# A change to a kernel

A Trainium2 kernel in raw Bass. Each change is traced through the code before it is run; then its result is given, and at the end why.

## The inputs

From the reference program:

~~~python
kernel_name = 'mk_decoder_preln_d2_seqx_r4_8cc0c0'
~~~

The reference program's inputs, by name, type and shape:

~~~text
x: float32 [8, 512, 256]
ctx_1024: float32 [8, 1024, 256]
L0_attn_A: float32 [64, 64]
L0_attn_dt_A: float32 []
L0_attn_B_w: float32 [64, 256]
L0_attn_B_b: float32 [64]
L0_attn_C_w: float32 [64, 256]
L0_attn_C_b: float32 [64]
L0_attn_D_w: float32 [256, 64]
L0_attn_D_b: float32 [256]
L0_attn_conv_w: float32 [256, 1, 3]
L0_attn_conv_b: float32 [256]
L0_attn_gate_w: float32 [512, 256]
L0_attn_gate_b: float32 [512]
L0_attn_ln_in_g: float32 [256]
L0_attn_ln_in_b: float32 [256]
L0_attn_ln_st_g: float32 [64]
L0_attn_ln_st_b: float32 [64]
L0_xattn_wq: float32 [256, 256]
L0_xattn_bq: float32 [256]
L0_xattn_wk: float32 [256, 256]
L0_xattn_bk: float32 [256]
L0_xattn_wv: float32 [256, 256]
L0_xattn_bv: float32 [256]
L0_xattn_wo: float32 [256, 256]
L0_xattn_bo: float32 [256]
L0_ffn_qweights: int32 [6, 256, 256]
L0_ffn_scales: float32 [6, 256, 16]
L0_ffn_biases: float32 [6, 256]
L0_ffn_lora_a: float32 [6, 32, 256]
L0_ffn_lora_b: float32 [6, 256, 32]
L0_ffn_ln_gamma: float32 [3, 256]
L0_ffn_ln_beta: float32 [3, 256]
L1_attn_qkv_w: float32 [768, 256]
L1_attn_qkv_b: float32 [768]
L1_attn_fc_w: float32 [256, 256]
L1_attn_fc_b: float32 [256]
L1_xattn_g1: float32 [256]
L1_xattn_b1: float32 [256]
L1_xattn_g2: float32 [256]
L1_xattn_b2: float32 [256]
L1_xattn_Wq: float32 [256, 1024]
L1_xattn_Wkv: float32 [256, 2048]
L1_xattn_Wout: float32 [1024, 256]
L1_ffn_w_gate: float32 [1024, 256]
L1_ffn_w_up: float32 [1024, 256]
L1_ffn_w_down: float32 [256, 1024]
~~~

## The kernel

This version passes the check below. Parts that the changes do not touch are left out, as marked.

~~~python
from contextlib import ExitStack
import concourse.bass as bass
from concourse import mybir
F32 = mybir.dt.float32
F32R = mybir.dt.float32r
BF16 = mybir.dt.bfloat16
I32 = mybir.dt.int32
ALU = mybir.AluOpType
ACT = mybir.ActivationFunctionType
AX = mybir.AxisListType
P = 128
B, T, D = 8, 512, 256
TC = 1024
NT = T // P
# ... lines 15 to 22 left out
DH = 16
GROUPS = 4
# ... lines 25 to 31 left out
XD = 64
XPAIRS = XH // 2
XK = TC + T
XT = XK // P
XC = XK // T
CT = TC // P
class Pools:
    def __init__(self, nc, ctx, tag):
        self.nc, self.ctx, self.tag = nc, ctx, tag
    def sb(self, name, shape, dt=F32):
        return self.ctx.enter_context(self.nc.sbuf_tensor(f"{self.tag}_{name}", shape, dt))
    def ps(self, name, shape, dt=F32):
        return self.ctx.enter_context(self.nc.psum_tensor(f"{self.tag}_{name}", shape, dt))
def sems(nc, ctx, tag, names):
    made = [nc.alloc_semaphore(f"{tag}_{n}") for n in names.split()]
    ctx.extend(made)
    return made
class NormBuffers:
# ... lines 50 to 56 left out
        self.rstd = pool.sb("rstd", [P, tiles])
# ... lines 58 to 70 left out
    def apply(self, dve, n, src, dst):
        dve.wait_ge(self.rstd_done, n + 1)
        for j in range(self.tiles):
            dve.tensor_scalar(dst(j), src(j), self.mv[:, j, 0:1], self.rstd[:, j:j + 1],
                              ALU.subtract, ALU.mult).then_inc(self.normed, 1)
# ... lines 76 to 102 left out
        pool_ = Pools(nc, ctx, "cw")
# ... lines 104 to 127 left out
def ssm_inputs(nc, io, g, semctx):
    with ExitStack() as ctx:
        pool_ = Pools(nc, ctx, "si")
# ... lines 131 to 144 left out
        xn = pool_.sb("xn", [P, NT, D])
# ... lines 146 to 156 left out
        shift = pool_.sb("shift", [P, CT])
        zeros = pool_.sb("zeros", [P, CT])
# ... lines 159 to 189 left out
        with nc.Block() as block:
# ... lines 191 to 361 left out
            def _(act):
                def norm_context(b):
                    act.wait_ge(shift_done, b + 1)
                    act.wait_ge(turned, 4 * b)
                    for j in range(CT):
                        act.activation(cn[:, j, :], raw[:, b % 2, j, :], ACT.Identity, bias=shift[:, j:j + 1],
                                       scale=cnorm.rstd[:, j:j + 1]).then_inc(cnorm.normed, 1)
                def pad(b):
# ... lines 370 to 372 left out
                    for c in range(KD):
                        act.activation(xpad[:, c, 1:T + 1], tp[:, c, :], ACT.Identity, bias=col("ln_in_b", c),
                                       scale=col("ln_in_g", c)).then_inc(xpad_done, 1)
                def keep_turned(b, r, c):
# ... lines 377 to 379 left out
                    act.activation(nf[:, r, c, :], t_ps[:, :], ACT.Identity, bias=col("xb1", c),
                                   scale=col("xg1", c)).then_inc(turn_kept, 1)
# ... lines 382 to 648 left out
        pool_ = Pools(nc, ctx, "sc")
# ... lines 650 to 940 left out
def ssm_outputs(nc, io, g, semctx):
    Y_STEPS = NT + 2
    HIGH_AFTER, LOW_AFTER = 2, 5
    with ExitStack() as ctx:
        pool_ = Pools(nc, ctx, "so")
# ... lines 946 to 964 left out
        x_done = sems(nc, semctx, "so", "x_even x_odd")
# ... lines 966 to 1092 left out
        pool_ = Pools(nc, ctx, tag)
# ... lines 1094 to 1183 left out
def attention_inputs(nc, io, g, semctx, tag, own_keys, wq, wk, wv, bq, bk, qstack, kstack, vaug, loads):
    KT = NT
    names = (wq, wk, wv) if own_keys else (wq,)
    with ExitStack() as ctx:
        pool_ = Pools(nc, ctx, tag)
# ... lines 1189 to 1196 left out
        xn = pool_.sb("xn", [P, NT, D])
# ... lines 1198 to 1200 left out
        norm = NormBuffers(nc, ctx, semctx, tag)
# ... lines 1202 to 1214 left out
        with nc.Block() as block:
# ... lines 1216 to 1341 left out
            def _(dve):
                def moments(b):
                    norm.moments(dve, b, lambda j: g.x[:, b * NT + j, :])
                def apply(b):
                    dve.wait_ge(xT_ready, b)
                    if own_keys and b:
                        dve.wait_ge(x_added, b)
                    norm.apply(dve, b, lambda j: g.x[:, b * NT + j, :], lambda j: xn[:, j, :])
# ... lines 1350 to 1394 left out
def attention(nc, io, g, semctx, tag, keys, loads, bo, bv, beside=None):
# ... lines 1396 to 1399 left out
    UNITS = B * GROUPS
# ... lines 1401 to 1406 left out
    scale = DH ** -0.5
# ... lines 1408 to 1447 left out
    with ExitStack() as ctx:
        pool_ = Pools(nc, ctx, tag)
# ... lines 1450 to 1456 left out
        on = pool_.sb("on", [P, NT, P])
        on_t = pool_.sb("on_t", [P, 2, KD, T])
        bv_wide = pool_.sb("bv_wide", [P, KD, P])
        bias = pool_.sb("bias", [P, D])
# ... lines 1461 to 1476 left out
        with nc.Block() as block:
# ... lines 1478 to 1601 left out
            def _(act):
# ... lines 1603 to 1611 left out
                def weight(unit, kt, h):
                    n = GH * (unit * KT + kt) + h
                    act.wait_ge(s_ready, n + 1)
                    act.activation(pr[:, 2 * (kt % 2) + h // 2, h % 2, :], s_ps[:, s_turns.bank("tile", n), :], ACT.Exp,
                                   scale=scale).then_inc(p_done, 1)
# ... lines 1617 to 1643 left out
            def _(dve):
# ... lines 1645 to 1659 left out
                def normalise(unit):
                    heads = m_ps[:, m_turns.bank("turn", unit), 0, :].rearrange("p (q h r) -> p q h r", q=NT, h=GH)
                    dve.wait_ge(turned, unit + 1)
                    dve.wait_ge(on_done, unit)
                    dve.reciprocal(inv[:, :, :], heads[:, :, :, DH]).then_inc(inv_done, 1)
                    dve.wait_ge(inv_done, unit + 1)
                    dve.wait_ge(back, unit // 2)
                    half = slice(64 * (unit % 2), 64 * (unit % 2) + 64)
                    dve.tensor_tensor(on[:, :, half].rearrange("p q (h d) -> p q h d", h=GH), heads[:, :, :, 0:DH],
                                      inv[:, :, :].unsqueeze(3).broadcast_to([P, NT, GH, DH]), ALU.mult).then_inc(on_done, 1)
                def add_output(n):
                    dve.wait_ge(proj_ready, n + 1)
                    dve.wait_ge(x_biased, n // NT + 1)
                    xj = g.x[:, n, :]
# ... lines 1674 to 1680 left out
                dve.tensor_tensor(bias[:, :], m_ps[:, m_turns.bank("bias", 0), 0, 0:D], g.row(bo), ALU.add).then_inc(bias_step, 1)
# ... lines 1682 to 1698 left out
FFN_BLOCKS = 3
# ... lines 1700 to 1704 left out
        pool_ = Pools(nc, ctx, "fw")
# ... lines 1706 to 1710 left out
        pool_ = Pools(nc, ctx, "fq")
# ... lines 1712 to 1737 left out
INNER = 1024
ROUND = 1.5 * 2.0 ** 23
QMAX = 127.0
class TernaryWeights:
# ... lines 1742 to 1744 left out
        pool_ = Pools(nc, ctx, "tw")
# ... lines 1746 to 1772 left out
    def on_gpsimd(self, pool):
# ... lines 1774 to 1776 left out
        for i in range(3):
# ... lines 1778 to 1781 left out
            for half in halves:
                pool.wait_ge(self.doubled, 2 * i + 2)
                pool.tensor_tensor(size[:, half], size[:, half], self.raw[:, i, half], ALU.subtract).then_inc(self.summed, 1)
# ... lines 1785 to 1798 left out
        pool.tensor_scalar(self.mean[:, :], self.spread[:, 0, :], 1.0 / (D * INNER), 1e-5, ALU.mult, ALU.max).then_inc(self.mean_done, 1)
        pool.wait_ge(self.inverted, 1)
        for i in range(3):
            for half in halves:
                raw = self.raw[:, i, half]
                pool.tensor_scalar(raw, raw, self.inverse[:, i:i + 1], ROUND, ALU.mult, ALU.add).then_inc(self.rounded, 1)
            for half in halves:
                raw = self.raw[:, i, half]
                pool.wait_ge(self.rounded, 4 * i + 2)
                pool.tensor_scalar(raw, raw, ROUND, -1.0, ALU.subtract, ALU.max).then_inc(self.rounded, 1)
# ... lines 1809 to 1814 left out
def lora_ffn(nc, io, g, semctx, weights):
# ... lines 1816 to 1819 left out
    with ExitStack() as ctx:
        pool_ = Pools(nc, ctx, "ff")
# ... lines 1822 to 1826 left out
        shift = pool_.sb("shift", [P, 2, NT])
        zeros = pool_.sb("zeros", [P, NT])
        xn = pool_.sb("xn", [P, 2, NT, D])
# ... lines 1830 to 1836 left out
        bias = pool_.sb("bias", [P, FFN_BLOCKS, D], F32R)
# ... lines 1838 to 1840 left out
        y_ps = [pool_.ps(f"y_ps{a}", [P, NT, D]) for a in range(2)]
# ... lines 1842 to 1844 left out
        (scaled_done, shift_done, xin_done) = sems(nc, semctx, "ffi", "scaled_done shift_done xin_done")
        (cleared, bias_high, bias_low, lora_ready, w_added, w_high, w_low, in_ready, hT_copied, ht_high, ht_low, y_ready,
         tp_ready, act_done, act_high, act_low, o_ready, h_done, back_ready, x_done) = sems(
# ... lines 1848 to 1857 left out
        with nc.Block() as block:
            @block.tensor
            def _(pe):
# ... lines 1861 to 1864 left out
                def tp_free(n):
# ... lines 1866 to 1869 left out
                    elif leaves_at(n - 1) is not None:
                        pe.wait_ge(x_done, n - BACK)
# ... lines 1872 to 1886 left out
                def first_linear(n):
# ... lines 1888 to 1895 left out
                    for j in range(NT):
# ... lines 1897 to 1903 left out
                        if j % 2:
                            last.then_inc(y_ready, 1)
# ... lines 1906 to 1921 left out
                def leave(b, n):
# ... lines 1923 to 1925 left out
                    else:
                        pe.wait_ge(x_done, b)
                    for j in range(NT):
                        for c in range(KD):
                            last = pe.transpose(back_ps[:, j, c * P:(c + 1) * P], hT[:, b, c, j * P:(j + 1) * P], g.ident[:, :])
# ... lines 1931 to 1945 left out
                for n in range(STEPS + 2):
# ... lines 1947 to 1952 left out
                    if enters_at(n) is not None:
                        pe.wait_ge(act_done, KD * (n + 1))
                        enter(enters_at(n))
                    if leaves_at(n) is not None:
# ... lines 1957 to 1960 left out
            def _(act):
                def weight_high(i):
                    act.wait_ge(w_added, i + 1)
                    act.activation(w_hi[:, i, :, :], w[:, i, :, :], ACT.Copy).then_inc(w_high, 1)
                def apply_in(b):
                    act.wait_ge(shift_done, b + 1)
                    if b >= 2:
                        act.wait_ge(in_ready, b - 1)
                    for j in range(NT):
                        act.activation(xin[:, b % 2, j, :], g.x[:, b * NT + j, :], ACT.Identity, bias=shift[:, b % 2, j:j + 1],
                                       scale=in_norms[b % 2].rstd[:, j:j + 1]).then_inc(xin_done, 1)
                def copy_in(b):
                    act.wait_ge(in_ready, b + 1)
                    if b < EARLY:
                        act.activation(ht_hi[:, b, :, :], tp[:, :, :], ACT.Copy).then_inc(ht_high, 1)
                    act.activation(hT[:, b, :, :], tp[:, :, :], ACT.Copy).then_inc(hT_copied, 1)
                def split_h(n):
# ... lines 1978 to 1982 left out
                    if n > 1:
                        act.wait_ge(y_ready, NT // 2 * (n - 1))
                    act.activation(ht_hi[:, par, :, :], hT[:, b, :, :], ACT.Copy).then_inc(ht_high, 1)
                def activate(n):
# ... lines 1987 to 1989 left out
                    for c in range(KD):
                        act.activation(act_t[:, c, :], tp[:, c, :], ACT.Gelu, bias=g.col(f"ffn_b{k}", c),
                                       scale=g.col(f"ffn_g{k}", c)).then_inc(act_done, 1)
# ... lines 1993 to 1995 left out
                    act.activation(act_hi[:, par, :, :], act_t[:, :, :], ACT.Copy).then_inc(act_high, 1)
                act.wait_ge(cleared, 3)
                act.activation(bias[0:1, :, :], g.rows[0:1, FFN_ROW:FFN_ROW + FFN_BLOCKS, :], ACT.Copy).then_inc(bias_high, 1)
                act.activation(bias_hi[32:33, :, :], g.rows[32:33, FFN_ROW:FFN_ROW + FFN_BLOCKS, :], ACT.Copy).then_inc(bias_high, 1)
# ... lines 2000 to 2011 left out
                for n in range(STEPS):
                    if enters_at(n) is None and n + 3 < STEPS:
                        split_h(n + 3)
                    activate(n)
                    if enters_at(n) is not None:
                        copy_in(enters_at(n))
                        split_h(n + 3)
                    if enters_at(n + 1) is not None:
# ... lines 2020 to 2023 left out
            def _(pool):
                def weight_low(i):
                    pool.wait_ge(w_high, i + 1)
                    pool.tensor_tensor(w_lo[:, i, :, :], w[:, i, :, :], w_hi[:, i, :, :].bitcast(F32), ALU.subtract).then_inc(w_low, 1)
                def split_h(n):
                    b, par = n % B, n % 2
                    pool.wait_ge(ht_high, n + 1)
                    pool.tensor_tensor(ht_lo[:, par, :, :], hT[:, b, :, :], ht_hi[:, par, :, :].bitcast(F32),
                                       ALU.subtract).then_inc(ht_low, 1)
                def in_norm(b):
                    norm = in_norms[b % 2]
                    if b >= 2:
                        pool.wait_ge(xin_done, NT * (b - 1))
                    norm.on_gpsimd(pool, b // 2, g)
                    pool.wait_ge(norm.rstd_done, b // 2 + 1)
                    pool.tensor_tensor(scaled[:, b % 2, :], norm.mv[:, :, 0], norm.rstd[:, :], ALU.mult).then_inc(scaled_done, 1)
                    pool.wait_ge(scaled_done, b + 1)
                    pool.tensor_tensor(shift[:, b % 2, :], zeros[:, :], scaled[:, b % 2, :], ALU.subtract).then_inc(shift_done, 1)
                def norm(n):
                    norms[n % 2].on_gpsimd(pool, n // 2, g)
                pool.memset(zeros[:, :], 0.0).then_inc(cleared, 1)
                pool.memset(bias[:, :, :].bitcast(F32), 0.0).then_inc(cleared, 1)
# ... lines 2046 to 2053 left out
                norm(0)
                in_norm(4)
                norm(1)
                split_h(2)
                in_norm(5)
                for n in range(STEPS):
                    if enters_at(n + 2) is not None:
                        in_norm(enters_at(n + 2))
                    if enters_at(n) is not None:
                        norm(n + 2)
                    if n + 3 < STEPS:
                        split_h(n + 3)
                    if enters_at(n) is None and n + 2 < STEPS:
                        norm(n + 2)
# ... lines 2068 to 2070 left out
            def _(dve):
# ... lines 2072 to 2074 left out
                def in_moments(b):
                    if b >= 2:
                        dve.wait_ge(shift_done, b - 1)
                    in_norms[b % 2].moments(dve, b // 2, lambda j: g.x[:, b * NT + j, :])
                def early_low(b):
                    dve.wait_ge(hT_copied, b + 1)
                    dve.tensor_tensor(ht_lo[:, b, :, :], tp[:, :, :], ht_hi[:, b, :, :].bitcast(F32), ALU.subtract).then_inc(ht_low, 1)
                def moments(n):
                    par = n % 2
                    for half in range(2):
                        dve.wait_ge(y_ready, NT // 2 * n + half + 1)
                        norms[par].some_stats(dve, lambda j: y_ps[par][:, j, :], (2 * half, 2 * half + 1))
                    norms[par].aggregate(dve, n // 2)
                def apply(n):
                    par = n % 2
                    if n > 1:
                        dve.wait_ge(tp_ready, n - 1)
                    norms[par].apply(dve, n // 2, lambda j: y_ps[par][:, j, :], lambda j: xn[:, par, j, :])
# ... lines 2093 to 2097 left out
                def low_act(n):
                    par = n % 2
                    dve.wait_ge(act_high, n + 1)
                    dve.tensor_tensor(act_lo[:, par, :, :], act_t[:, :, :], act_hi[:, par, :, :].bitcast(F32),
                                      ALU.subtract).then_inc(act_low, 1)
                def add_x(b):
                    dve.wait_ge(back_ready, b + 1)
                    xb = g.x[:, b * NT:(b + 1) * NT, :]
                    dve.tensor_tensor(xb, xb, back_ps, ALU.add).then_inc(x_done, 1)
# ... lines 2107 to 2109 left out
                dve.tensor_tensor(bias[32:33, :, :], g.rows[32:33, FFN_ROW:FFN_ROW + FFN_BLOCKS, :],
                                  bias_hi[32:33, :, :].bitcast(F32), ALU.subtract).then_inc(bias_low, 1)
# ... lines 2112 to 2125 left out
                apply(0)
                for n in range(STEPS + 2):
                    if 0 < n <= STEPS:
                        add_h(n - 1, 0)
                    if n + 1 < STEPS:
                        apply(n + 1)
# ... lines 2132 to 2135 left out
                    if leaves_at(n) is not None:
                        add_x(leaves_at(n))
                    if enters_at(n + 2) is not None:
# ... lines 2139 to 2141 left out
class LatentWeights:
    def __init__(self, nc, io, ctx):
        pool_ = Pools(nc, ctx, "lw")
# ... lines 2145 to 2180 left out
    def split_high(self, act):
        act.wait_ge(self.first_loaded, 16)
        act.activation(self.n_parts[:, 0, :, :], self.nT[:, :, :], ACT.Copy).then_inc(self.n_high, 1)
    def split_low(self, dve, b):
        dve.wait_ge(self.n_high, b + 1)
        dve.tensor_tensor(self.n_parts[:, 1, :, :], self.nT[:, :, :], self.n_parts[:, 0, :, :].bitcast(F32),
                          ALU.subtract).then_inc(self.n_low, 1)
def latent_inputs(nc, io, g, semctx, weights):
    with ExitStack() as ctx:
        pool_ = Pools(nc, ctx, "li")
        x1 = pool_.sb("x1", [P, NT, D])
        xn = pool_.sb("xn", [P, NT, D])
# ... lines 2193 to 2196 left out
        tp = pool_.ps("tp", [P, KD, T])
# ... lines 2198 to 2201 left out
        with nc.Block() as block:
# ... lines 2203 to 2221 left out
            def _(pe):
                pe.wait_ge(xv_loaded, 16)
                for b in range(B):
# ... lines 2225 to 2229 left out
                    for c in range(KD):
                        for j in range(NT):
                            last = pe.transpose(tp[:, c, j * P:(j + 1) * P], xn[:, j, c * P:(c + 1) * P], g.ident[:, :])
# ... lines 2233 to 2236 left out
            def _(act):
                for b in range(B):
# ... lines 2239 to 2244 left out
                    for c in range(KD):
                        act.activation(nT[:, par, c, :], tp[:, c, :], ACT.Identity, bias=g.col("xb2", c),
                                       scale=g.col("xg2", c)).then_inc(nT_done, 1)
# ... lines 2248 to 2259 left out
            def _(dve):
                def moments(b, it, par):
                    xnorm.moments(dve, b, lambda j: g.x[:, b * NT + j, :])
                def batch(b, par, it, has_next):
                    if b:
                        dve.wait_ge(xnorm2.normed, NT * b)
                    xnorm.apply(dve, b, lambda j: g.x[:, b * NT + j, :], lambda j: x1[:, j, :])
# ... lines 2267 to 2271 left out
                    xnorm2.apply(dve, b, lambda j: x1[:, j, :], lambda j: xn[:, j, :])
# ... lines 2273 to 2276 left out
def latent_attention(nc, io, g, semctx, weights):
    scale = XD ** -0.5
# ... lines 2279 to 2281 left out
    ROUNDS, LAG = XT // 2, 4
# ... lines 2283 to 2289 left out
    with ExitStack() as ctx:
        pool_ = Pools(nc, ctx, "la")
# ... lines 2292 to 2295 left out
        pr = pool_.sb("pr", [P, LAG, 2, T])
# ... lines 2297 to 2304 left out
        m_ps = pool_.ps("m_ps", [P, 2, T])
        s_ps = pool_.ps("s_ps", [P, 3, T])
        o_ps = pool_.ps("o_ps", [P, T])
        misc = pool_.ps("misc", [P, 2, T])
# ... lines 2309 to 2314 left out
        (n_loaded, cleared, proj_ready, high_done, low_done, v_done, m_ready, m_reduced, neg_done, negT_ready,
         dup_done, shift_done, s_ready, p_done, pv_done, acc_done, ot_done, den_ready, den_kept, den_turned, rden_done, out_ready, x_done) = sems(
            nc, semctx, "la", "n_loaded cleared proj_ready high_done low_done v_done m_ready m_reduced neg_done negT_ready "
            "dup_done shift_done s_ready p_done pv_done acc_done ot_done den_ready den_kept den_turned rden_done out_ready x_done")
# ... lines 2319 to 2332 left out
        with nc.Block() as block:
# ... lines 2334 to 2373 left out
            def _(pe):
# ... lines 2375 to 2402 left out
                def max_pair(unit, b, p, i):
# ... lines 2404 to 2409 left out
                    if i == 0 and unit >= 3:
                        pe.wait_ge(x_done, 2 * ADDS * (unit - 2))
# ... lines 2412 to 2422 left out
                def shifts(unit):
                    pe.wait_ge(neg_done, unit + 1)
                    for qt in range(NT):
                        last = pe.transpose(misc[:, SHIFT_BANK, qt * P:(qt + 1) * P], neg[:, qt, :], g.ident[:, :])
# ... lines 2427 to 2435 left out
                def weigh(unit, par, st, h):
# ... lines 2437 to 2439 left out
                    last = pe.matmul(o_ps[XD * h:XD * h + XD, :], vf[:, par, st, XD * h:XD * h + XD], pr[:, st % LAG, h, :],
# ... lines 2441 to 2457 left out
                def unit_steps(b, p, has_prev, has_next):
                    unit, par = b * XPAIRS + p, p % 2
                    np_, nb = (p + 1) % XPAIRS, b + (p + 1) // XPAIRS
                    pe.wait_ge(shift_done, 2 * unit + 2)
# ... lines 2462 to 2465 left out
                    for m in range(ROUNDS):
# ... lines 2467 to 2474 left out
                        if m == 0 and has_next:
                            if nb and np_ == 0:
                                pe.wait_ge(n_loaded, 16 * nb)
                            if has_prev:
                                pe.wait_ge(x_done, max(ADDS * (2 * (unit - 1) - 1), 0))
# ... lines 2480 to 2496 left out
                        if m == SUMS and has_prev:
# ... lines 2498 to 2500 left out
                            else:
                                pe.wait_ge(x_done, 2 * ADDS * (unit - 1))
                            denominators(unit - 1, 1 - par)
                        if m == OUT and has_prev:
                            if has_next:
                                pe.wait_ge(shift_done, 2 * (unit + 2))
# ... lines 2507 to 2521 left out
                pe.wait_ge(x_done, 2 * ADDS * (B * XPAIRS - 1))
# ... lines 2523 to 2527 left out
            def _(act):
                def split_high(b):
                    act.wait_ge(n_loaded, 16 * b)
                    act.activation(n_parts[:, 0, :, :], nT[:, :, :], ACT.Copy).then_inc(n_high, 1)
                def high_parts(unit, par, i):
                    act.wait_ge(proj_ready, PROJ * unit + i + 1)
                    for h in range(2):
                        rows = slice(XD * h, XD * h + XD)
                        dst = q_hl[rows, par, h, :] if i == 0 else k_hh[rows, par, h, own]
                        act.activation(dst, misc[rows, BANK[i], :], ACT.Copy).then_inc(high_done, 1)
                def copy_v(unit, par):
                    act.wait_ge(proj_ready, PROJ * (unit + 1))
                    own_v = misc[:, BANK[2], :] if unit else o_ps[:, :]
                    act.activation(vf[:, par, TC // P:XT, :], own_v.rearrange("p (t n) -> p t n", t=4), ACT.Copy).then_inc(v_done, 1)
                def shift_rows(unit, par):
                    act.wait_ge(negT_ready, unit + 1)
                    for h in range(2):
                        act.activation(q_hs[XD:XD + 1, par, h, :], misc[32 * h:32 * h + 1, SHIFT_BANK, :], ACT.Copy).then_inc(shift_done, 1)
                def keep_output(unit):
                    act.wait_ge(pv_done, XT * (unit + 1))
                    act.wait_ge(out_ready, 2 * unit)
                    act.activation(ot[:, :], o_ps[:, :], ACT.Copy).then_inc(ot_done, 1)
                def keep_sums(unit):
# ... lines 2551 to 2553 left out
                    act.activation(den[:, :].rearrange("r (p q) -> r q p", q=NT), misc[:, SUM_BANK, :].rearrange("r (q p) -> r q p", q=NT),
                                   ACT.Copy).then_inc(den_kept, 1)
                def unit_steps(b, p, has_prev, has_next):
                    unit = b * XPAIRS + p
                    for m in range(ROUNDS):
                        if m == VALUES and has_next:
                            copy_v(unit + 1, (p + 1) % 2)
                        for st in (2 * m, 2 * m + 1):
                            if has_prev or st >= LAG:
                                act.wait_ge(pv_done, unit * XT + st - LAG + 1)
                                act.wait_ge(acc_done, unit * XT + st - LAG + 1)
                            for h in range(2):
                                act.wait_ge(s_ready, 2 * (unit * XT + st) + h + 1)
                                act.activation(pr[:, st % LAG, h, :], s_ps[:, (2 * st + h) % 3, :], ACT.Exp, scale=scale).then_inc(p_done, 1)
# ... lines 2568 to 2586 left out
            def _(pool):
# ... lines 2588 to 2591 left out
                def unit_steps(b, p, has_prev, has_next):
                    unit = b * XPAIRS + p
                    for st in range(XT):
                        exps, total = pr[:, st % LAG, :, :], acc[:, p % 2, :, :]
                        if st == 0:
# ... lines 2597 to 2599 left out
                            pool.tensor_tensor(total, exps, ones[:, 0:1].unsqueeze(1).broadcast_to([P, 2, T]),
                                               ALU.mult).then_inc(acc_done, 1)
# ... lines 2602 to 2607 left out
            def _(dve):
                def low_parts(unit, par, i):
                    for h in range(2):
# ... lines 2611 to 2617 left out
                        dve.tensor_tensor(low, misc[rows, BANK[i], :], high.bitcast(F32), ALU.subtract).then_inc(low_done, 1)
# ... lines 2619 to 2627 left out
                def invert(unit):
                    dve.wait_ge(den_turned, 32 * (unit + 1))
                    dve.wait_ge(x_done, 2 * ADDS * unit)
                    dve.reciprocal(rden[:, :, :], den_t[:, :, :]).then_inc(rden_done, 1)
                def add_output(unit, b, jj):
# ... lines 2633 to 2635 left out
                    for h in range(2):
                        for j in range(2):
                            t = 2 * jj + j
                            xt = g.x[:, b * NT + t, :]
                            dve.wait_ge(x_done, done + j + 1 if h else done)
                            dve.scalar_tensor_tensor(out=xt, in0=out_banks(jj)[:, h, j * D:(j + 1) * D], scalar=rden[:, h, t:t + 1],
                                                     in1=xt, op0=ALU.mult, op1=ALU.add).then_inc(x_done, 1)
# ... lines 2643 to 2666 left out
                    reduce_pair(0, i)
                dve.wait_ge(cleared, CLEARS)
                negate(0)
                units(unit_steps)
                invert(B * XPAIRS - 1)
                for jj in range(2):
                    add_output(B * XPAIRS - 1, B - 1, jj)
def ternary_ffn(nc, io, g, semctx):
    KI = INNER // P
    with ExitStack() as ctx:
        pool_ = Pools(nc, ctx, "tf")
        wq = [pool_.sb(f"wq{i}", [P, KD * INNER], BF16) for i in range(3)]
        w_gate = wq[0][:, :].rearrange("p (k n) -> p k n", k=KD)
        w_up = wq[1][:, :].rearrange("p (k n) -> p k n", k=KD)
        w_down = wq[2][:, :].rearrange("p (k n) -> p k n", k=KI)
        wmean = g.wmean
        xn = pool_.sb("xn", [P, NT, D])
        rnd = pool_.sb("rnd", [P, NT, D])
        xq = pool_.sb("xq", [P, NT, D], BF16)
        xqT = pool_.sb("xqT", [P, KD, T], BF16)
        amax = pool_.sb("amax", [P, NT])
        inv = pool_.sb("inv", [P, NT])
# ... lines 2689 to 2701 stand in the diff
        norm = NormBuffers(nc, ctx, semctx, "tf")
# ... lines 2703 to 2715 stand in the diff
        MOMENTS, APPLY, UNITS, INTEGERS, TOKENS = 3, 0, 1, 2, 3
        def of(n, slot, ahead=1):
            b, j = divmod(n, NT)
            return b + ahead if j == slot and n < TILES and b + ahead < B else None
        with nc.Block() as block:
            @block.sync
            def _(sp):
                for i in range(3):
                    sp.dma_start(wq[i][:, :], io["tern"][i]).then_inc(w_loaded[i], 16)
                for b in range(B - 1):
                    sp.wait_ge(x_done, NT * (b + 1))
                    sp.dma_start(io["out"][b].rearrange("(j p) d -> p j d", p=P), g.x[:, b * NT:(b + 1) * NT, :]).then_inc(out_stored, 16)
                for n in range(TILES - NT, TILES):
                    sp.wait_ge(x_done, n + 1)
                    sp.dma_start(io["out"][B - 1][n % NT * P:(n % NT + 1) * P, :], g.x[:, n, :]).then_inc(out_stored, 16)
                sp.wait_ge(out_stored, 16 * (B - 1 + NT))
            @block.tensor
            def _(pe):
                def turn_tokens(b):
                    pe.wait_ge(xq_done, b + 1)
                    pe.wait_ge(xT_done, b)
                    for c in range(KD):
                        for j in range(NT):
                            last = pe.transpose(tp[:, c, j * P:(j + 1) * P], xq[:, j, c * P:(c + 1) * P], g.ident_bf[:, :])
                    last.then_inc(tp_ready, 1)
                def gate(n):
                    if n % NT == 0:
                        pe.wait_ge(xT_done, n // NT + 1)
                    pe.wait_ge(gated_done, n)
                    hidden(n, g_ps, w_gate).then_inc(g_ready, 1)
                def up(n):
                    pe.wait_ge(h_done, n)
                    hidden(n, u_ps, w_up).then_inc(u_ready, 1)
                def hidden(n, ps, w):
                    rows = slice(n % NT * P, n % NT * P + P)
                    for half in range(2):
                        for k in range(KD):
                            last = pe.matmul(ps[:, half, :], xqT[:, k, rows], w[:, k, half * T:(half + 1) * T],
# ... lines 2754 to 2763 stand in the diff
                    pe.wait_ge(x_done, n)
                    for k in range(KI):
                        last = pe.matmul(y_ps[:, 0:D], hqT[:, k, :], w_down[:, k, :], start=(k == 0), stop=(k == KI - 1))
                    last.then_inc(y_ready, 1)
                turn_tokens(0)
                pe.wait_ge(w_loaded[0], 16)
                gate(0)
                pe.wait_ge(w_loaded[1], 16)
                up(0)
                for n in range(TILES + LAG):
                    if n >= LAG:
                        if n == LAG:
                            pe.wait_ge(w_loaded[2], 16)
                        down(n - LAG)
                    if n + 1 < TILES:
                        gate(n + 1)
                        up(n + 1)
                    if 0 < n <= TILES:
                        turn_hidden(n - 1)
                    if of(n, INTEGERS) is not None:
# ... lines 2784 to 2796 stand in the diff
                    for j in range(NT):
                        act.activation(rnd[:, j, :], xn[:, j, :], ACT.Identity, bias=round_c[:, 0:1],
                                       scale=inv[:, j:j + 1]).then_inc(xround, 1)
                def keep_tokens(b):
                    act.wait_ge(tp_ready, b + 1)
                    act.wait_ge(u_ready, NT * b)
                    act.activation(xqT[:, :, :], tp[:, :, :], ACT.Copy).then_inc(xT_done, 1)
                def gate(n):
                    b, j = divmod(n, NT)
                    act.wait_ge(g_ready, n + 1)
                    act.wait_ge(xstep, XSTEPS * (b + 1))
                    if n > 1:
                        act.wait_ge(h_done, n - 1)
                    act.activation(gated[:, n % 2, :], g_ps[:, :, :].rearrange("p a n -> p (a n)"), ACT.Silu,
# ... lines 2811 to 2825 stand in the diff
                for n in range(TILES + LAG):
                    if 0 < n <= TILES:
                        round_hidden(n - 1)
                    if of(n, INTEGERS) is not None:
                        round_tokens(of(n, INTEGERS))
                    if of(n, TOKENS) is not None:
# ... lines 2832 to 2845 stand in the diff
                    pool.wait_ge(norm.rstd_done, b + 1)
                    pool.tensor_tensor(scaled[:, :], norm.mv[:, :, 0], norm.rstd[:, :], ALU.mult).then_inc(scaled_done, 1)
# ... lines 2848 to 2853 stand in the diff
                    if b:
                        dve.wait_ge(shift_done, b)
                    norm.moments(dve, b, lambda j: g.x[:, b * NT + j, :])
                def token_maxima(b):
                    dve.wait_ge(xn_done, NT * (b + 1))
                    dve.tensor_reduce(amax[:, :], xn[:, :, :], AX.X, ALU.max, apply_absolute_value=True).then_inc(xstep, 1)
                    dve.wait_ge(xstep, XSTEPS * b + 1)
                    dve.tensor_scalar(amax[:, :], amax[:, :], 1e-5, 1.0 / QMAX, ALU.max, ALU.mult).then_inc(xstep, 1)
                    dve.wait_ge(xstep, XSTEPS * b + 2)
                    dve.wait_ge(xround, NT * b)
                    dve.reciprocal(inv[:, :], amax[:, :]).then_inc(xstep, 1)
                def token_units(b):
                    dve.wait_ge(xstep, XSTEPS * b + 3)
                    for i in range(2):
                        dve.tensor_scalar(unit[:, b % 2, i, :], amax[:, :], wmean[:, i:i + 1], None, ALU.mult).then_inc(xstep, 1)
                def token_integers(b):
                    dve.wait_ge(xround, NT * (b + 1))
                    dve.wait_ge(tp_ready, b)
                    dve.tensor_scalar(xq[:, :, :], rnd[:, :, :], ROUND, QMAX, ALU.subtract, ALU.min).then_inc(xq_done, 1)
                def hidden(n):
                    b, j = divmod(n, NT)
                    hs = h[:, n % 2, :]
                    dve.wait_ge(u_ready, n + 1)
                    dve.wait_ge(gated_done, n + 1)
                    if n > 1:
                        dve.wait_ge(hr_done, n - 1)
                    dve.scalar_tensor_tensor(out=hs, in0=u_ps[:, :, :].rearrange("p a n -> p (a n)"), scalar=unit[:, b % 2, 1, j:j + 1],
                                             in1=gated[:, n % 2, :], op0=ALU.mult, op1=ALU.mult).then_inc(h_done, 1)
                    dve.wait_ge(h_done, n + 1)
                    if n:
                        dve.wait_ge(hstep, HSTEPS * n)
                    dve.tensor_reduce(hmax[:, :], hs, AX.X, ALU.max, apply_absolute_value=True).then_inc(hstep, 1)
                def hidden_units(n):
                    dve.wait_ge(hstep, HSTEPS * n + 1)
# ... lines 2888 to 2908 stand in the diff
                moments(1)
                token_integers(0)
# ... lines 2911 to 2920 stand in the diff
                        token_maxima(of(n, UNITS))
                        token_units(of(n, UNITS))
                    if of(n, INTEGERS) is not None:
                        token_integers(of(n, INTEGERS))
                    if of(n, MOMENTS, 2) is not None:
                        moments(of(n, MOMENTS, 2))
class Shared:
    def __init__(self, nc, ctx):
        pool_ = Pools(nc, ctx, "g")
        self.x = pool_.sb("x", [P, B * NT, D])
        self.ident = pool_.sb("ident", [P, P])
        self.ident_bf = pool_.sb("ident_bf", [P, P], BF16)
        self.neg_half = pool_.sb("neg_half", [P, 16])
        self.eps = pool_.sb("eps", [P, 16])
        self.sum_eps = pool_.sb("sum_eps", [P, 16])
        self.cols = pool_.sb("cols", [P, len(COLS), KD])
        self.rows = pool_.sb("rows", [P, len(ROWS), D])
        self.wmean = pool_.sb("wmean", [P, 4])
    def col(self, name, c):
        return self.cols[:, COLS.index(name), c:c + 1]
    def row(self, name):
        return self.rows[:, ROWS.index(name), :]
# ... lines 2943 to 2947 left out
def build(nc, io):
# ... lines 2949 to 2952 left out
    io["tern"] = nc.dram_tensor("scratch_tern", (3, P, KD * INNER), BF16, kind="Internal").ap()
# ... lines 2954 to 3045 left out
~~~

## The check

Each version is built for the chip and then run in the instruction-level simulator with its race detector on. The run must end, and the outputs must be finite and agree with the reference within bounds. A version can fail by a data race, a semaphore race, a deadlock, NaN or inf, wrong values, a read of memory that it has not written, or a refusal by the build. The simulator fills memory that was never written with NaN and refuses most reads of bytes that still belong to an earlier tile. The race detector takes semaphore waits and drains, with what follows from them, as order. Queue order serves between TensorE's matmuls and transposes, except in the row-tile case below; on another engine it does not order a compute instruction's write after an earlier compute instruction's read, whatever the distance. It also counts as data races, when nothing orders them, two engines on one PSUM bank and 32-partition quadrant, reads included; two matmuls from different row tiles of one tiling mode into one bank and quadrant; and two Pool instructions in which different Q7 cores both read or both write the same 16 partitions, the cores being counted from each operand's start partition. A wait on an engine's compute instruction covers its earlier compute instructions. Most reads of SBUF or PSUM bytes last written under another tensor's name are refused, padding included.

## Change 1, to the kernel above

~~~diff
--- before.py
+++ after.py
@@ -2689,13 +2689,13 @@
         unit = pool_.sb("unit", [P, 2, 2, NT])
         gated = pool_.sb("gated", [P, 2, INNER])
         h = pool_.sb("h", [P, 2, INNER])
-        hr = pool_.sb("hr", [P, INNER])
-        hq = pool_.sb("hq", [P, 2, INNER], BF16)
+        hr = pool_.sb("hr", [P, 2, INNER])
         hqT = pool_.sb("hqT", [P, KI, P], BF16)
         hmax = pool_.sb("hmax", [P, 1])
         hinv = pool_.sb("hinv", [P, 2])
-        hunit = pool_.sb("hunit", [P, 2])
+        hunit = pool_.sb("hunit", [P, 4])
         round_c = pool_.sb("round_c", [P, 1])
+        unround = pool_.sb("unround", [P, 1])
         scaled = pool_.sb("scaled", [P, NT])
         shift = pool_.sb("shift", [P, NT])
         zeros = pool_.sb("zeros", [P, NT])
@@ -2703,13 +2703,13 @@
         tp = pool_.ps("tp", [P, KD, T], BF16)
         g_ps = pool_.ps("g_ps", [P, 2, T])
         u_ps = pool_.ps("u_ps", [P, 2, T])
-        ht_ps = pool_.ps("ht_ps", [P, KI, P], BF16)
+        ht_ps = pool_.ps("ht_ps", [P, KI, P])
         y_ps = pool_.ps("y_ps", [P, T])
         w_loaded = sems(nc, semctx, "tf", "gate_loaded up_loaded down_loaded")
         (xstep, xround, xq_done, tp_ready, xT_done, g_ready, u_ready, gated_done, h_done,
-         hstep, hr_done, hq_done, ht_ready, hT_done, y_ready, x_done, out_stored, constants_set, scaled_done, shift_done, xn_done) = sems(
+         hstep, hr_done, ht_ready, hT_done, y_ready, x_done, out_stored, constants_set, scaled_done, shift_done, xn_done) = sems(
             nc, semctx, "tf", "xstep xround xq_done tp_ready xT_done g_ready u_ready gated_done h_done "
-            "hstep hr_done hq_done ht_ready hT_done y_ready x_done out_stored constants_set scaled_done shift_done xn_done")
+            "hstep hr_done ht_ready hT_done y_ready x_done out_stored constants_set scaled_done shift_done xn_done")
         HSTEPS = 4
         XSTEPS = 5
         TILES, LAG = NT * B, 2
@@ -2754,10 +2754,10 @@
                                              start=(k == 0), stop=(k == KD - 1))
                     return last
                 def turn_hidden(n):
-                    pe.wait_ge(hq_done, n + 1)
+                    pe.wait_ge(hr_done, n + 1)
                     pe.wait_ge(hT_done, n)
                     for k in range(KI):
-                        last = pe.transpose(ht_ps[:, k, :], hq[:, n % 2, k * P:(k + 1) * P], g.ident_bf[:, :])
+                        last = pe.transpose(ht_ps[:, k, :], hr[:, n % 2, k * P:(k + 1) * P], g.ident[:, :])
                     last.then_inc(ht_ready, 1)
                 def down(n):
                     pe.wait_ge(hT_done, n + 1)
@@ -2784,13 +2784,6 @@
                         turn_tokens(of(n, INTEGERS))
             @block.scalar
             def _(act):
-                def apply(b):
-                    act.wait_ge(shift_done, b + 1)
-                    act.wait_ge(xstep, max(XSTEPS * (b - 1) + 1, 0))
-                    act.wait_ge(xround, NT * b)
-                    for j in range(NT):
-                        act.activation(xn[:, j, :], g.x[:, b * NT + j, :], ACT.Identity, bias=shift[:, j:j + 1],
-                                       scale=norm.rstd[:, j:j + 1]).then_inc(xn_done, 1)
                 def round_tokens(b):
                     act.wait_ge(xstep, XSTEPS * b + 3)
                     act.wait_ge(xq_done, b)
@@ -2811,15 +2804,15 @@
                                    scale=unit[:, b % 2, 0, j:j + 1]).then_inc(gated_done, 1)
                 def round_hidden(n):
                     act.wait_ge(hstep, HSTEPS * n + 3)
-                    act.wait_ge(hq_done, n)
-                    act.activation(hr[:, :], h[:, n % 2, :], ACT.Identity, bias=round_c[:, 0:1],
+                    if n > 1:
+                        act.wait_ge(ht_ready, n - 1)
+                    act.activation(hr[:, n % 2, :], h[:, n % 2, :], ACT.Identity, bias=round_c[:, 0:1],
                                    scale=hinv[:, n % 2:n % 2 + 1]).then_inc(hr_done, 1)
                 def keep_hidden(n):
                     act.wait_ge(ht_ready, n + 1)
                     act.wait_ge(y_ready, n)
-                    act.activation(hqT[:, :, :], ht_ps[:, :, :], ACT.Copy).then_inc(hT_done, 1)
-                act.wait_ge(constants_set, 2)
-                apply(0)
+                    act.activation(hqT[:, :, :], ht_ps[:, :, :], ACT.Identity, bias=unround[:, 0:1]).then_inc(hT_done, 1)
+                act.wait_ge(constants_set, 3)
                 round_tokens(0)
                 keep_tokens(0)
                 gate(0)
@@ -2832,14 +2825,11 @@
                         keep_tokens(of(n, TOKENS))
                     if n + 1 < TILES:
                         gate(n + 1)
-                    if of(n, APPLY) is not None:
-                        apply(of(n, APPLY))
                     if 0 < n <= TILES:
                         keep_hidden(n - 1)
             @block.gpsimd
             def _(pool):
-                pool.memset(zeros[:, :], 0.0).then_inc(constants_set, 1)
-                for b in range(B):
+                def normalise(b):
                     if b:
                         pool.wait_ge(xn_done, NT * b)
                     norm.on_gpsimd(pool, b, g)
@@ -2848,6 +2838,25 @@
                     pool.wait_ge(scaled_done, b + 1)
                     pool.wait_ge(constants_set, 1)
                     pool.tensor_tensor(shift[:, :], zeros[:, :], scaled[:, :], ALU.subtract).then_inc(shift_done, 1)
+                    pool.wait_ge(shift_done, b + 1)
+                    pool.wait_ge(xstep, max(XSTEPS * (b - 1) + 1, 0))
+                    pool.wait_ge(xround, NT * b)
+                    for j in range(NT):
+                        pool.tensor_scalar(xn[:, j, :], g.x[:, b * NT + j, :], norm.rstd[:, j:j + 1], shift[:, j:j + 1],
+                                           ALU.mult, ALU.add).then_inc(xn_done, 1)
+                def finish(n):
+                    pool.wait_ge(y_ready, n + 1)
+                    pool.wait_ge(hstep, HSTEPS * (n + 1))
+                    xj = g.x[:, n, :]
+                    pool.scalar_tensor_tensor(out=xj, in0=y_ps[:, 0:D], scalar=hunit[:, n % 4:n % 4 + 1], in1=xj,
+                                              op0=ALU.mult, op1=ALU.add).then_inc(x_done, 1)
+                pool.memset(zeros[:, :], 0.0).then_inc(constants_set, 1)
+                normalise(0)
+                for n in range(TILES + LAG):
+                    if n >= LAG:
+                        finish(n - LAG)
+                    if of(n, APPLY) is not None:
+                        normalise(of(n, APPLY))
             @block.vector
             def _(dve):
                 def moments(b):
@@ -2888,21 +2897,11 @@
                     dve.tensor_scalar(hmax[:, :], hmax[:, :], 1e-5, 1.0 / QMAX, ALU.max, ALU.mult).then_inc(hstep, 1)
                     dve.wait_ge(hstep, HSTEPS * n + 2)
                     dve.reciprocal(hinv[:, n % 2:n % 2 + 1], hmax[:, :]).then_inc(hstep, 1)
-                    if n > 1:
-                        dve.wait_ge(x_done, n - 1)
-                    dve.tensor_scalar(hunit[:, n % 2:n % 2 + 1], hmax[:, :], wmean[:, 2:3], None, ALU.mult).then_inc(hstep, 1)
-                def hidden_integers(n):
-                    dve.wait_ge(hr_done, n + 1)
-                    if n > 1:
-                        dve.wait_ge(ht_ready, n - 1)
-                    dve.tensor_scalar(hq[:, n % 2, :], hr[:, :], ROUND, QMAX, ALU.subtract, ALU.min).then_inc(hq_done, 1)
-                def finish(n):
-                    dve.wait_ge(y_ready, n + 1)
-                    dve.wait_ge(hstep, HSTEPS * (n + 1))
-                    xj = g.x[:, n, :]
-                    dve.scalar_tensor_tensor(out=xj, in0=y_ps[:, 0:D], scalar=hunit[:, n % 2:n % 2 + 1], in1=xj,
-                                             op0=ALU.mult, op1=ALU.add).then_inc(x_done, 1)
+                    if n > 3:
+                        dve.wait_ge(x_done, n - 3)
+                    dve.tensor_scalar(hunit[:, n % 4:n % 4 + 1], hmax[:, :], wmean[:, 2:3], None, ALU.mult).then_inc(hstep, 1)
                 dve.memset(round_c[:, :], ROUND).then_inc(constants_set, 1)
+                dve.memset(unround[:, :], -ROUND).then_inc(constants_set, 1)
                 moments(0)
                 token_maxima(0)
                 token_units(0)
@@ -2911,10 +2910,6 @@
                 for n in range(TILES + LAG):
                     if n < TILES:
                         hidden(n)
-                    if n >= LAG:
-                        finish(n - LAG)
-                    if 0 < n <= TILES:
-                        hidden_integers(n - 1)
                     if n < TILES:
                         hidden_units(n)
                     if of(n, UNITS) is not None:
~~~

### Trace

1. The hunks, in order.
   - Buffers: `hr` becomes `[P, 2, INNER]` F32, `hq` goes, `hunit` grows to `[P, 4]`, `unround` `[P, 1]` is new.
   - PSUM: `ht_ps` changes from BF16 to F32, shape `[P, KI, P]`. Semaphore `hq_done` goes.
   - `turn_hidden` waits on `hr_done` and transposes `hr[:, n % 2]` with `g.ident`.
   - Scalar: `apply` goes; `round_hidden` waits on `ht_ready`; `keep_hidden` adds `unround`; `constants_set` is awaited at 3.
   - GpSimd: `normalise(b)` takes over the writes of `xn`; `finish(n)` moves there and reads `y_ps`.
   - Vector: `hidden_integers` and `finish` go; the `hunit` ring has four columns, with the wait `x_done >= n - 3`; `unround` gets a memset.

2. PSUM space. `tp` is BF16 [2, 512], 2048 bytes, one bank. `g_ps` is F32 [2, 512], two banks. `u_ps` is two banks. `ht_ps` was 8*128*2 = 2048 bytes, one bank, and is now 8*128*4 = 4096 bytes, two banks. `y_ps` is 512*4, one bank. The sum is 1+2+2+2+1 = 8 banks, exactly 16 KiB. It fits, and each `ht_ps[:, k, :]` of 512 bytes stays within one bank.

3. SBUF space. `hr` grows from 4096 to 8192 bytes and `hq` gives back 4096. Net growth is a few bytes for `hunit` and `unround`. This closes.

4. The transposes. Does an F32 `hr` suit its identity and output? `g.ident` is F32 `[P, P]`, `hr` is F32, `ht_ps` is F32, so the dtypes agree. The values are h/scale + 1.5*2^23, integers near 12582912, carried by a transpose of F32, which passes data through. `latent_inputs` transposes F32 with `g.ident` in the same form. The exact passage of such large values is a matter of the transpose mode, in which the output takes the input dtype uncast.

5. `keep_hidden`: Identity with scale 1 and bias `unround` = -12582912 gives the integer exactly in the fused affine. The old path also took `min` with QMAX. The maximum ratio is |h|/(max/127), about 127 up to rounding, so the round gives at most 127. BF16 holds 127 exactly. The dropped clamp changes nothing in practice.

6. Semaphores of the hidden path. `round_hidden(n)` writes `hr[:, n % 2]` after `ht_ready >= n - 1`, which is transposes of n-2 done. At n=0 and n=1 there is no earlier reader. At n=2 it waits for 1, which is `turn_hidden(0)`. At n=31 it waits for 30, slot 1, last read by `turn_hidden(29)`, the 30th increment. This closes. `hidden(n)` waits `hr_done >= n - 1` before it rewrites `h[:, n % 2]`; this is the read of n-2. It closes as well.

7. `hinv[:, n % 2]` is rewritten by `hidden_units(n)` after `hidden(n)` on the same queue, whose `hr_done >= n - 1` covers the read of `round_hidden(n-2)`. `hmax` is rewritten after `HSTEPS * n`, so its `hunit` reader has finished.

8. The `hunit` ring. `hidden_units(n)` writes column n % 4 after `x_done >= n - 3`. The column's last reader is `finish(n-4)`, increment number n-3. At n=4 the wait is 1, `finish(0)`. At n=31 it is 28, `finish(27)`, column 3. The ring is sound in order.

9. `constants_set`: zeros by Pool, `round_c` and `unround` by Vector, total 3. Scalar waits for 3, all of them. Pool waits `constants_set >= 1` before it reads `zeros`. Which increment can meet it? A Vector memset can meet it first, so the wait by itself does not prove `zeros` written. Before the change the same mixture stood with two increments. However, `pool.memset` is followed by `norm.on_gpsimd` and waits on `rstd_done` and `scaled_done`, Pool's own later increments. A wait on an engine's compute instruction covers its earlier compute instructions, so `scaled_done >= 1` orders the memset of `zeros`. The added Vector memset changes neither point.

10. `normalise(b)` on Pool. `shift_done >= b + 1` covers `shift`, and `rstd_done` covers `rstd`. `xn` was read by `token_maxima(b-1)`, covered by `xstep >= 5(b-1)+1`, and by `round_tokens(b-1)`, covered by `xround >= 4b`. The next `normalise` waits `xn_done >= 4b` before it rewrites `rstd` and `shift`. `moments(b)` on Vector waits only `shift_done >= b` before it rewrites `norm.mv`; `xn` no longer reads `mv`, and `scaled` did so earlier. The operands of `tensor_scalar` are all SBUF and legal for Pool.

11. `finish(n)` on Pool: `pool.scalar_tensor_tensor(out=xj, in0=y_ps[:, 0:D], ...)`. What memory is `in0`? `y_ps = pool_.ps("y_ps", [P, T])`, made by `nc.psum_tensor`, so it is PSUM. "PSUM — Partial Sum Buffer" in the Trainium skill states that GpSimd cannot touch PSUM, having neither read nor write port there, and that a GpSimd op with a PSUM operand fails the back end's verifier. No copy of `y_ps` to SBUF stands between `down` and `finish`. The operand breaks a hardware rule at build, before any simulated instruction. The call is made for n = 0 to 31, so it is emitted without condition.

12. The order of steps, for a hang. Pool runs `finish(n-2)` and then `normalise(of(n, APPLY))`. At n=4, `of(4, 0)` gives block 2, and `normalise(2)` waits `xstep >= 6` and `xround >= 8`. `round_tokens(1)` runs on Scalar at `of(2, INTEGERS)`, in iteration n=2, so both can be met. `down(n)` waits `x_done >= n`, `finish(n-1)`, which Pool issues one iteration earlier. No cycle is visible there.

13. Weighing. The PSUM budget, the rings, the semaphore counts and the rounding arithmetic all close. The PSUM operand of the Pool instruction stands in every build, whatever the schedule, and is met before any race or value could show. The forecast is a refusal by the build at `finish`.

Verdict before the run: the build refuses it (chance of passing: 3 in 100).

### Result

The version was refused by the build.

~~~text
ValueError: I-64482: Engine Pool is invalid for TensorScalarPtr instruction. Must be DVE. A scalar_tensor_tensor runs only on the Vector engine (DVE), and the compiler refuses the program. Use nc.vector.scalar_tensor_tensor
  line 2940, in phase: program(nc, io, g, used, *args)
  line 2830, in ternary_ffn: @block.gpsimd
  line 2857, in _: finish(n - LAG)
  line 2851, in finish: pool.scalar_tensor_tensor(out=xj, in0=y_ps[:, 0:D], scalar=hunit[:, n % 4:n % 4 + 1], in1=xj,
~~~

## Trying a fix

The message says that `scalar_tensor_tensor` runs only on the Vector engine and that Pool is invalid for it; the call stands in `finish`, reached from `finish(n - LAG)`. Change 1 moved `finish` under `@block.gpsimd` and renamed `dve.scalar_tensor_tensor` to `pool.scalar_tensor_tensor`. Step 11 condemned the same call, but for its PSUM operand `y_ps`, a rule that the message does not name. Replacing the instruction alone would therefore leave a second fault. A repair has to put both the operation and its read of `y_ps` on an engine that is allowed them. Vector had `finish` before the change and needs no staging buffer or further semaphore. Scalar evacuation followed by a Pool addition would need both. The four-column `hunit` ring, Pool's `normalise` and the direct transposes of `hr` can all stay.

~~~diff
--- before.py
+++ after.py
@@ -2845,15 +2845,7 @@
                         pool.tensor_scalar(xn[:, j, :], g.x[:, b * NT + j, :], norm.rstd[:, j:j + 1], shift[:, j:j + 1],
                                            ALU.mult, ALU.add).then_inc(xn_done, 1)
-                def finish(n):
-                    pool.wait_ge(y_ready, n + 1)
-                    pool.wait_ge(hstep, HSTEPS * (n + 1))
-                    xj = g.x[:, n, :]
-                    pool.scalar_tensor_tensor(out=xj, in0=y_ps[:, 0:D], scalar=hunit[:, n % 4:n % 4 + 1], in1=xj,
-                                              op0=ALU.mult, op1=ALU.add).then_inc(x_done, 1)
                 pool.memset(zeros[:, :], 0.0).then_inc(constants_set, 1)
                 normalise(0)
                 for n in range(TILES + LAG):
-                    if n >= LAG:
-                        finish(n - LAG)
                     if of(n, APPLY) is not None:
                         normalise(of(n, APPLY))
@@ -2901,4 +2893,10 @@
                         dve.wait_ge(x_done, n - 3)
                     dve.tensor_scalar(hunit[:, n % 4:n % 4 + 1], hmax[:, :], wmean[:, 2:3], None, ALU.mult).then_inc(hstep, 1)
+                def finish(n):
+                    dve.wait_ge(y_ready, n + 1)
+                    dve.wait_ge(hstep, HSTEPS * (n + 1))
+                    xj = g.x[:, n, :]
+                    dve.scalar_tensor_tensor(out=xj, in0=y_ps[:, 0:D], scalar=hunit[:, n % 4:n % 4 + 1], in1=xj,
+                                             op0=ALU.mult, op1=ALU.add).then_inc(x_done, 1)
                 dve.memset(round_c[:, :], ROUND).then_inc(constants_set, 1)
                 dve.memset(unround[:, :], -ROUND).then_inc(constants_set, 1)
@@ -2911,4 +2909,6 @@
                     if n < TILES:
                         hidden(n)
+                    if n >= LAG:
+                        finish(n - LAG)
                     if n < TILES:
                         hidden_units(n)
~~~

Vector may run the instruction and read `y_ps`, so the refusal goes. `finish(n - 2)` stands before `hidden_units(n)`, whose wait for `x_done >= n - 3` names the earlier `finish(n - 4)`; no cycle follows. `down(n - 2)` needs only `finish(n - 3)`. The remaining risk is what the refusal hid: the F32 transposes and Pool's `normalise` in the simulator. Their counts close in the printed code, so a pass is likely. Chance of passing: 87 in 100.

The patched version passed the check.

The run confirms the engine move and, with it, the full eight banks and Pool's `tensor_scalar` with two pointer scalars; no hunk was tested alone, and nothing ran on a chip. The patch cures the fault but gives up `finish` beside Vector's work on Pool. In the forecast, "`down(n - 2)` needs only `finish(n - 3)`" is false: `down` also has `pe.wait_ge(hT_done, n + 1)`.

## Why change 1 failed

The deciding rule is the builder's and ties an instruction to an engine, whatever memory its operands are in. The PSUM rule of step 11 is a separate one on the same line, so a form of the operation that Pool accepts would still have an illegal input. Before the change both rules were kept, because `finish` ran in the Vector block, on an engine that has the instruction and reads PSUM.

On a chip. The build refuses this version, so no program exists and nothing reaches a chip.

The trace in hindsight. Step 11 chose the right call by a different rule. It rested the refusal on the memory of `in0`, and step 13 names "The PSUM operand of the Pool instruction" as the reason. That rule is real and broken there, but it is not what the build reported. In step 10, the words "`xn` no longer reads `mv`" name a difference that is not there: the removed `apply` also took only `shift` and `norm.rstd` beside `g.x`. The order that the step finds is not affected.

The counts hold: 8 banks in step 2, `x_done` 28 for n = 31 in step 8, and `xstep` 6 with `xround` 8 for block 2 in step 12. Step 10's "legal for Pool" also holds for two pointer scalars, since the patched version keeps that `tensor_scalar` and passed. It keeps the F32 transpose and the `unround` bias of steps 4 and 5, and the ring of step 8, as well.

To carry over. When an instruction moves from the Vector engine to Pool, check first that Pool has that instruction at all (`scalar_tensor_tensor` is DVE only), and then that none of its operands lies in PSUM.
